# Graph network: node norm, linear message passes, gated message pass

A Trainium2 kernel in raw Bass, and a series of changes to it. Each change is traced through the code, then its result is given.

The kernel normalises 12500 node rows into feat, then runs linear passes and a gated pass over 400000 edges in 625 chunks of 640. In each pass GpSimd gathers source rows, VectorE builds one-hot windows of 64 columns, TensorE multiplies them into p_seg, and VectorE adds each window into sums. skewed emits the chunk stages of every engine but GpSimd as a software pipeline over 125 bodies of five chunks, with block stages for 100 nodes at larger skews, and left_blocks handles the remaining blocks after the rounds. Engines are ordered by counting semaphores, many primed with CREDIT = 5, so that free_at asks for an earlier use to be over and done_at for the current one. PSUM is full in both kinds of pass: five banks of p_seg and three of p_node, or four of p_edge and two each of p_seg and p_node.

## The inputs

The reference program's inputs, by name, type and shape:

~~~text
x: float32 [12500, 96]
src: int32 [400000]
dst: int32 [400000]
edge_attr_32: float32 [400000, 32]
L0_gnn_W0: float32 [2, 96, 96]
L0_gnn_b0: float32 [2, 96]
L0_gnn_W1: float32 [2, 96, 96]
L0_gnn_b1: float32 [2, 96]
L0_gnn_W2: float32 [2, 192, 96]
L0_gnn_b2: float32 [2, 96]
L1_gnn_mW1: float32 [128, 96]
L1_gnn_mb1: float32 [96]
L1_gnn_mW2: float32 [96, 96]
L1_gnn_mb2: float32 [96]
L1_gnn_gW1: float32 [128, 96]
L1_gnn_gb1: float32 [96]
L1_gnn_gW2: float32 [96, 1]
L1_gnn_gb2: float32 [1]
L1_gnn_uW1: float32 [192, 96]
L1_gnn_ub1: float32 [96]
L1_gnn_uW2: float32 [96, 96]
L1_gnn_ub2: float32 [96]
L1_gnn_ln_g: float32 [96]
L1_gnn_ln_b: float32 [96]
~~~

## The kernel

This version passes the check below. Parts that the changes do not touch are left out, as marked.

~~~python
import concourse.bass as bass
from concourse import mybir
from contextlib import ExitStack
F32 = mybir.dt.float32
I32 = mybir.dt.int32
ALU = mybir.AluOpType
ACT = mybir.ActivationFunctionType
AX = mybir.AxisListType
N, E, D, ED = 12500, 400000, 96, 32
D1 = D + 1
P = 128
EPS = 1e-5
UNROLL = 5
TILES = 5
CE = TILES * P
CHUNKS = E // CE
BODIES = CHUNKS // UNROLL
WIN_BITS = 6
WIN = 1 << WIN_BITS
ROUNDS_MAX = (N - 1) // WIN + 1
SCRATCH = N + WIN
NB = 100
BL = 5
GN = NB * BL
GROUPS = N // GN
GBODIES = GROUPS // UNROLL
# ... lines 27 to 31 left out
CREDIT = 5
def free_at(count, back):
    return count + (CREDIT + 1 - back)
def done_at(count):
    return count + (CREDIT + 1)
def skewed(eng, bodies, before, stages, blocks=(), blocks_before=None):
    most = max(skew for _, skew in [*stages, *blocks])
    peeled = max(1, -(-most // UNROLL))
    def place(first, k, skew):
        back = -(-max(skew - k, 0) // UNROLL)
        return (first - back if back else first), k - skew + UNROLL * back
    def emit(first, k, wanted):
        for stage, skew in blocks:
            j, kk = place(first, k, skew)
            if wanted(skew) and kk == 0 and not (isinstance(j, int) and j == bodies - 1):
                stage(j, j + blocks_before)
        for stage, skew in stages:
            if wanted(skew):
                body, kk = place(first, k, skew)
                total = body + before if before is not None else body
                stage(body * UNROLL + kk, kk, total * UNROLL + kk, total)
    for item in range(peeled * UNROLL):
        emit(item // UNROLL, item % UNROLL, lambda skew: item >= skew)
    with eng.Fori(peeled, bodies) as b:
        for k in range(UNROLL):
            emit(b, k, lambda skew: True)
    for item in range(most):
        emit(bodies + item // UNROLL, item % UNROLL, lambda skew: item < skew)
def gnn(nc, x, src, dst_tiles, dst_rows, edge_t, W0T, b0, W1T, b1, W2, b2, mW1, mb1, mW2T, mb2,
# ... lines 61 to 63 left out
    with ctx:
        def sb(name, shape, dt=F32):
            return ctx.enter_context(nc.sbuf_tensor(name, shape, dt))
# ... lines 67 to 99 left out
        def semaphores(own):
            used = []
            def name(n):
                used.append(nc.alloc_semaphore(name=n))
                return used[-1]
# ... lines 105 to 109 left out
        passed = ctx.enter_context(nc.semaphore("passed"))
        def hold(eng):
            eng.sem_inc(passed, 1)
        def node_rows(table, g):
            return table[bass.ds(g * GN, GN), :].rearrange("(b p) f -> p b f", p=NB)
        def columns(t, rows, g):
            return t[0:rows, bass.ds(g * GN, GN)]
        def over(col, width=D):
            return col.unsqueeze(2).broadcast_to([NB, BL, width])
        def node_norm_first():
            with ExitStack() as own:
                names, slots = semaphores(own)
                def ps(name, shape):
                    return own.enter_context(nc.psum_tensor(name, shape, F32))
                def tmp(name, shape, dt=F32):
                    return own.enter_context(nc.sbuf_tensor(name, shape, dt))
# ... lines 126 to 180 left out
                def _(sp):
                    sp.sem_inc(row_free, CREDIT)
                    def load(g, k, count, body):
                        sp.wait_ge(row_done, free_at(count, BACK5[k]))
                        sp.dma_start(xin[:, k, :, :], node_rows(x, g)).then_inc(x_ready[k], 16)
                    def store(g, k, count, body):
                        sp.wait_ge(row_done, done_at(count))
                        sp.dma_start(node_rows(rows_h, g), row[:, k, :, :]).then_inc(row_stored[k], 16)
                    def stored(g, k, count, body):
                        sp.wait_ge(row_stored[k], 16 * (body + 1))
                        sp.sem_inc(row_free, 1)
                    skewed(sp, GBODIES, None, [(load, 0), (store, 3), (stored, 4)])
                @block.gpsimd
                def _(pool):
                    pool.memset(ident[:, :], 0.0).then_inc(sel_set, 1)
                    pool.wait_ge(sel_set, 1)
                    pool.affine_select(out=ident[:, :], in_=ident[:, :], compare_op=ALU.not_equal,
                                       fill=1.0, base=0, pattern=[[-1, P]], channel_multiplier=1)\
                        .then_inc(sel_set, 1)
                    pool.iota(window_i[:, :], pattern=[[1, WIN]], base=0, channel_multiplier=0)\
                        .then_inc(iota_done, 1)
                    pool.iota(nodes_i[:, :], pattern=[[NB, BODIES]], base=0, channel_multiplier=0)\
                        .then_inc(nodes_done, 1)
                    pool.dma_start(dst_c, dst_rows).then_inc(dst_in, 16)
                    pool.dma_start(dst_i, dst_tiles).then_inc(tiles_in, 16)
                    pool.wait_ge(iota_done, 1)
                    pool.wait_ge(nodes_done, 1)
                    pool.memset(feat[D:D1, :], 1.0).then_inc(ones_done, 1)
                    pool.wait_ge(min_done, 2)
                    pool.dma_start(extents[0], lo[:, :]).then_inc(ext_out, 16)
                    pool.dma_start(extents[1], hi[:, :]).then_inc(ext_out, 16)
                    pool.wait_ge(ext_out, 32)
                    flat = extents.rearrange("a b u -> a (b u)")
                    pool.dma_start(starts[:, :], flat[0:1, :].partition_broadcast(P)).then_inc(ext_in, 16)
                    pool.dma_start(his, flat[1:2, :].partition_broadcast(P)).then_inc(ext_in, 16)
                    pool.wait_ge(ext_in, 32)
                    pool.wait_ge(ones_done, 1)
                @block.vector
                def _(dve):
                    dve.memset(last_row[:, :], 0.0).then_inc(consts, 1)
                    dve.memset(msg[:, :, :, D:D1], 1.0).then_inc(consts, 1)
                    dve.memset(eps_col[:, :], EPS).then_inc(consts, 1)
                    dve.wait_ge(consts, 3)
# ... lines 224 to 246 left out
                    def shifts(g, k, count, body):
# ... lines 248 to 251 left out
                        dve.scalar_tensor_tensor(out=shift[:, k, :], in0=mean_var[:, k, :, 0],
                                                 scalar=-1.0, in1=std[:, k, :], op0=ALU.mult,
                                                 op1=ALU.mult).then_inc(norm_done, 1)
                    def keep(g, k, count, body):
                        dve.wait_ge(turned, count + 1)
                        dve.tensor_copy(columns(feat, D, g), p_t[:, RING2[k], 0:GN])\
                            .then_inc(feat_done, 1)
                    skewed(dve, GBODIES, None, [(statistics, 0), (shifts, 1), (keep, 3)])
                    dve.wait_ge(ext_in, 32)
# ... lines 261 to 264 left out
                    dve.wait_ge(wide, 4)
                    dve.tensor_reduce(widest[:, 0:1], his, AX.X, ALU.max).then_inc(wide, 1)
                    dve.wait_ge(wide, 5)
                    dve.tensor_copy(widest_i[:, 0:1], widest[:, 0:1]).then_inc(wide, 1)
                    dve.wait_ge(wide, 6)
                    dve.tensor_scalar(widest_i[:, 1:2], widest_i[:, 0:1], WIN_BITS, None,
                                      ALU.arith_shift_right).then_inc(wide, 1)
                    dve.wait_ge(wide, 7)
                    dve.tensor_scalar(widest[:, 1:2], widest_i[:, 1:2], 1.0, None, ALU.add).then_inc(wide, 1)
                    dve.wait_ge(wide, 8)
                    dve.tensor_copy(rounds_i[:, :], widest[:, 1:2]).then_inc(wide, 1)
                    dve.tensor_scalar(rounds_w[:, :], widest[:, 1:2], float(WIN), None, ALU.mult)\
                        .then_inc(wide, 1)
                    dve.tensor_tensor(ahead[:, :].rearrange("p (b u) -> p b u", u=UNROLL),
                                      starts[:, :].rearrange("p (b u) -> p b u", u=UNROLL),
                                      nodes_f[:, :].unsqueeze(2).broadcast_to([P, BODIES, UNROLL]),
                                      ALU.subtract).then_inc(wide, 1)
                    dve.wait_ge(wide, 11)
                    dve.tensor_reduce(widest[:, 2:3], ahead[:, :], AX.X, ALU.min).then_inc(wide, 1)
                    dve.wait_ge(wide, 12)
                    dve.tensor_scalar(widest[:, 3:4], widest[:, 2:3], float(-NB), None, ALU.is_ge)\
                        .then_inc(wide, 1)
                    dve.tensor_scalar(widest[:, 4:5], widest[:, 1:2], 1.0, None, ALU.is_le).then_inc(wide, 1)
                    dve.wait_ge(wide, 14)
                    dve.tensor_tensor(widest[:, 5:6], widest[:, 3:4], widest[:, 4:5], ALU.mult)\
                        .then_inc(wide, 1)
                    dve.wait_ge(wide, 15)
# ... lines 292 to 295 left out
                    dve.tensor_scalar(widest[:, 6:7], widest[:, 5:6], float(-SCRATCH), float(SCRATCH),
                                      ALU.mult, ALU.add).then_inc(wide, 1)
                    dve.wait_ge(wide, 18)
                    dve.tensor_tensor(widest[:, 9:10], widest[:, 8:9], widest[:, 7:8], ALU.subtract)\
                        .then_inc(wide, 1)
                    dve.tensor_copy(first_left[:, :], widest[:, 7:8]).then_inc(wide, 1)
                    dve.tensor_scalar(nodes_f[:, :], nodes_f[:, :], widest[:, 6:7], None, ALU.max)\
                        .then_inc(wide, 1)
                    dve.wait_ge(wide, 21)
                    dve.tensor_copy(left_base[:, :], widest[:, 9:10]).then_inc(wide, 1)
                    dve.tensor_copy(block_at[:, :], nodes_f[0:1, :]).then_inc(wide, 1)
                    dve.wait_ge(wide, 23)
# ... lines 308 to 314 left out
                def _(act):
                    for to, of in loads:
                        act.dma_start(to, of).then_inc(w_in, 16)
                    act.sem_inc(std_done, CREDIT)
                    act.sem_inc(row_done, CREDIT)
                    act.wait_ge(consts, 4)
                    def root(g, k, count, body):
                        act.wait_ge(var_done, count + 1)
                        act.wait_ge(norm_done, free_at(count, BACK5[k]))
                        act.activation(std[:, k, :], mean_var[:, k, :, 1], ACT.Sqrt,
                                       bias=eps_col[:, :]).then_inc(std_done, 1)
                    def relu(g, k, count, body):
                        act.wait_ge(norm_done, done_at(count))
                        act.wait_ge(row_free, free_at(count, BACK5[k]))
                        for b in range(BL):
                            i = act.activation(row[:, k, b, :], xin[:, k, b, :], ACT.Relu,
                                               scale=std[:, k, b:b + 1], bias=shift[:, k, b:b + 1])
                        i.then_inc(row_done, 1)
                    skewed(act, GBODIES, None, [(root, 0), (relu, 1)])
                    act.wait_ge(w_in, 16 * len(loads))
                    act.mul(gb2_half[:, :], gb2_half[:, :], 0.5).then_inc(halved, 1)
                    act.wait_ge(w_mul, 1)
                    for n, to in enumerate((wa[:, 0, :], wa[:, 1, :], wb[:, 0, :], wb[:, 1, :], wu_sum[:, :])):
                        act.activation(to, p_w[:, n, 0:D], ACT.Copy).then_inc(w_out, 1)
                    act.wait_ge(w_out, 5)
                    act.wait_ge(halved, 1)
                @block.tensor
                def _(pe):
                    pe.wait_ge(sel_set, 2)
                    def turn(g, k, count, body):
                        pe.wait_ge(row_done, done_at(count))
                        pe.wait_ge(feat_done, free_at(count, BACK2[k]))
                        for b in range(BL):
                            i = pe.transpose(p_t[:, RING2[k], b * NB:(b + 1) * NB], row[:, k, b, :],
                                             ident[0:NB, 0:NB])
                        i.then_inc(turned, 1)
                    skewed(pe, GBODIES, None, [(turn, 0)])
                    pe.wait_ge(w_in, 16 * len(loads))
                    pe.wait_ge(consts, 4)
                    for i in range(2):
                        pe.matmul(p_w[:, i, 0:D], w1t[:, i, :], w2a[:, i, :], start=True, stop=False)
                        pe.matmul(p_w[:, i, 0:D], last_row[:, :], b2r[:, i, :], start=False, stop=True)
                        pe.matmul(p_w[:, 2 + i, 0:D], w0t[:, i, :], w2b[:, i, :], start=True, stop=True)
                    pe.matmul(p_w[:, 4, 0:D], mw2t[:, :], uw1b[:, :], start=True, stop=True).then_inc(w_mul, 1)
        def block_rows(table, j):
            return table[bass.ds(j * NB, NB), :]
        def rounds_of(eng):
            return eng.value_load(rounds_i[0:1, 0:1], min_val=1, max_val=ROUNDS_MAX)
        def left_blocks(eng, stages):
            left = eng.value_load(first_left[0:1, 0:1], min_val=0, max_val=BODIES - 1)
            base = eng.value_load(left_base[0:1, 0:1], min_val=0, max_val=ROUNDS_MAX * (BODIES - 1))
            with eng.Fori(left, BODIES) as j:
                for stage in stages:
                    stage(j, base + j)
        def columns_at(eng, reg, j):
            eng.reg_load(reg, block_at[0:1, bass.ds(j, 1)])
            return eng.snap(reg, min_val=0, max_val=SCRATCH)
        def load_index(sp, idx_ready, rows_used):
            def indices(chunk, k, count, body):
                sp.wait_ge(rows_used, free_at(count, BACK5[k]))
                sp.dma_start(idx[:, k, :], src[bass.ds(chunk, 1)].rearrange("c p t -> (c p) t"))\
                    .then_inc(idx_ready[k], 16)
            return indices
        def gathered_at(body):
            return body * (16 * TILES) + 16 * TILES
        def gather_rows(pool, table, width, pitch, idx_ready, gathered, free):
            rounds = rounds_of(pool)
            with pool.Fori(0, rounds) as r:
                with pool.Fori(0, BODIES) as b:
                    for k in range(UNROLL):
# ... lines 385 to 389 left out
                        for t in range(TILES):
                            pool.indirect_dma_start(
                                got[:, k, t * pitch:t * pitch + width], None, table,
                                bass.IndirectOffsetOnAxis(idx[:, k, t:t + 1], axis=0))\
                                .then_inc(gathered[k], 16)
        def one_hot(dve, chunk, k):
            rel = dst_rel[:, bass.ds(chunk * TILES, TILES)].unsqueeze(2).broadcast_to([P, TILES, WIN])
            cols = window[:, :].unsqueeze(1).broadcast_to([P, TILES, WIN])
            return dve.tensor_tensor(hot[:, k, :, :], rel, cols, ALU.is_equal)
        def add_window(dve, chunk, p_seg_slot, start_reg):
            dve.reg_load(start_reg, start_i[0:1, bass.ds(chunk, 1)])
            start = dve.snap(start_reg, min_val=0, max_val=N)
            where = sums[0:D1, bass.ds(start, WIN)]
            return dve.tensor_tensor(where, where, p_seg_slot, ALU.add)
        def move_windows(dve, moved, r):
            dve.tensor_scalar(dst_rel[:, :], dst_rel[:, :], float(-WIN), None, ALU.add).then_inc(moved, 1)
            dve.tensor_scalar(start_f[:, :], start_f[:, :], float(WIN), None, ALU.add).then_inc(moved, 1)
            dve.wait_ge(moved, r * 3 + 2)
            dve.tensor_scalar(start_i[:, :], start_f[:, :], float(N), None, ALU.min).then_inc(moved, 1)
            dve.wait_ge(moved, r * 3 + 3)
            hold(dve)
        def restore_windows(dve, back):
            dve.tensor_scalar(dst_rel[:, :], dst_rel[:, :], rounds_w[:, 0:1], None, ALU.add).then_inc(back, 1)
            dve.tensor_copy(start_f[:, :], start0[:, :]).then_inc(back, 1)
            dve.tensor_copy(start_i[:, :], start0[:, :]).then_inc(back, 1)
            dve.wait_ge(back, 3)
        def linear_pass(name, layer, table, last):
            with ExitStack() as own:
                names, slots = semaphores(own)
                def tmp(n, shape):
                    return own.enter_context(nc.sbuf_tensor(name + n, shape, F32))
                p_seg = own.enter_context(nc.psum_tensor(name + "seg", [D1, 5, 512], F32))
                p_node = own.enter_context(nc.psum_tensor(name + "node", [P, 3, 512], F32))
# ... lines 423 to 451 left out
                def _(sp):
                    sp.sem_inc(row_free, CREDIT)
                    if last:
                        sp.sem_inc(mid_free, CREDIT)
                    rounds = rounds_of(sp)
                    def load(j, done):
                        sp.wait_ge(mid_done, free_at(done, 1))
                        sp.dma_start(x_row[:, :], block_rows(x, j)).then_inc(x_ready, 16)
                    def store_mid(j, done):
                        sp.wait_ge(mid_done, done_at(done))
                        sp.dma_start(block_rows(x_mid, j), mid[:, :]).then_inc(mid_stored, 16)
                    def mid_is_stored(j, done):
                        sp.wait_ge(mid_stored, done * 16 + 16)
                        sp.sem_inc(mid_free, 1)
                    def store_x1(j, done):
                        sp.wait_ge(row_done, done_at(done))
                        sp.dma_start(block_rows(rows_x1, j), row[:, :]).then_inc(row_stored, 16)
                    def store_pre(j, done):
                        sp.wait_ge(pre_kept, done_at(done))
                        sp.dma_start(block_rows(rows_p, j), pre_row[:, :]).then_inc(row_stored, 16)
                    def row_is_stored(j, done):
                        sp.wait_ge(row_stored, done * 16 + 16)
                        sp.sem_inc(row_free, 1)
                    if last:
                        blocks = [(load, 16), (store_mid, 20), (mid_is_stored, 21), (store_pre, 22),
                                  (row_is_stored, 23)]
                    else:
                        blocks = [(store_x1, 19), (row_is_stored, 20)]
                    with sp.Fori(0, rounds) as r:
                        skewed(sp, BODIES, r * BODIES, [(load_index(sp, idx_ready, seg_done), 0)],
                               blocks, r * (BODIES - 1))
                    left_blocks(sp, [stage for stage, _ in blocks])
                @block.gpsimd
                def _(pool):
                    gather_rows(pool, table, D, D1, idx_ready, gathered, seg_done)
                @block.tensor
                def _(pe):
                    pe.sem_inc(seg_done, CREDIT)
                    pe.sem_inc(y_done, CREDIT)
                    pe.sem_inc(turned, CREDIT)
                    if last:
                        pe.sem_inc(pre_done, CREDIT)
                        pe.wait_ge(ones_set, 1)
                        hold(pe)
                    rounds = rounds_of(pe)
                    at_reg = pe.alloc_register(name + "pe_at")
                    pe.wait_ge(zeroed, 1)
                    hold(pe)
                    def project(j, done):
                        at = columns_at(pe, at_reg, j)
                        pe.wait_ge(y_t_done, free_at(done, 1))
                        pe.wait_ge(feat_done, free_at(done, 1))
                        hold(pe)
                        pe.matmul(p_proj, wa[:, layer, :], feat[:, bass.ds(at, NB)], start=True, stop=False)
                        pe.matmul(p_proj, wb[:, layer, :], sums[0:D1, bass.ds(at, NB)], start=False,
                                  stop=True).then_inc(proj_done, 1)
                    def to_rows(j, done):
                        pe.wait_ge(y_t_done, done_at(done))
                        pe.wait_ge(y_used, free_at(done, 1))
                        pe.transpose(p_y, y_t[:, :], ident[0:D, 0:D]).then_inc(y_done, 1)
                    def turn(j, done):
                        pe.wait_ge(row_done, done_at(done))
                        pe.wait_ge(feat_done, free_at(done, 1))
                        if last:
                            pe.wait_ge(pre_kept, free_at(done, 1))
                        pe.transpose(p_turn, row[:, :], ident[0:NB, 0:NB]).then_inc(turned, 1)
                    def make_table(j, done):
                        pe.wait_ge(feat_done, done_at(done))
                        pe.wait_ge(turned_kept, done + 1)
                        pe.matmul(p_pre, turned_s[:, :], w_pre[:, :], start=True, stop=True)\
                            .then_inc(pre_done, 1)
                    with pe.Fori(0, rounds) as r:
                        def segment(chunk, k, count, body):
                            pe.wait_ge(gathered[k], gathered_at(body))
                            pe.wait_ge(hot_done, count + 1)
                            pe.wait_ge(added, free_at(count, BACK5[k]))
                            for t in range(TILES):
                                i = pe.matmul(p_seg[:, k, 0:WIN], rows_of(k)[:, t, :], hot[:, k, t, :],
                                              start=t == 0, stop=t == TILES - 1)
                            i.then_inc(seg_done, 1)
                        def project_within(j, done):
                            pe.wait_ge(added, (r * BODIES + j) * UNROLL + (2 * UNROLL + CREDIT))
                            hold(pe)
                            project(j, done)
                        blocks = ([(make_table, 16)] if last else []) \
                            + [(turn, 15), (to_rows, 12), (project_within, 11)]
                        skewed(pe, BODIES, r * BODIES, [(segment, 0)], blocks, r * (BODIES - 1))
                    pe.wait_ge(added, rounds * CHUNKS + CREDIT)
                    hold(pe)
                    left_blocks(pe,
                                [project, to_rows, turn] + ([make_table] if last else []))
                @block.scalar
                def _(act):
                    act.sem_inc(y_t_done, CREDIT)
                    act.sem_inc(std_done, CREDIT)
                    act.sem_inc(feat_done, CREDIT)
                    if last:
                        act.sem_inc(std2_done, CREDIT)
                        act.sem_inc(pre_kept, CREDIT)
                        act.sem_inc(row_done, CREDIT)
                    rounds = rounds_of(act)
                    at_reg = act.alloc_register(name + "act_at")
                    def copy_y(j, done):
                        act.wait_ge(proj_done, done + 1)
                        act.wait_ge(y_done, free_at(done, 1))
                        act.activation(y_t[:, :], p_proj, ACT.Copy).then_inc(y_t_done, 1)
                    def root(j, done):
                        act.wait_ge(var_done, done + 1)
                        act.wait_ge(y_used, free_at(done, 1))
                        act.activation(std[:, :], mean_var[:, 1:2], ACT.Sqrt, scale=D / (D - 1))\
                            .then_inc(std_done, 1)
                    def root2(j, done):
                        act.wait_ge(var2_done, done + 1)
                        act.wait_ge(row_done, free_at(done, 1))
                        act.activation(std2[:, :], mean_var2[:, 1:2], ACT.Sqrt, bias=eps_col[:, :])\
                            .then_inc(std2_done, 1)
                    def relu(j, done):
                        act.wait_ge(norm_done, done_at(done))
                        act.wait_ge(turned, free_at(done, 1))
                        act.activation(row[:, :], mid[:, :], ACT.Relu, scale=std2[:, 0:1],
                                       bias=shift[:, 0:1]).then_inc(row_done, 1)
                    def keep(j, done):
                        at = columns_at(act, at_reg, j)
                        act.wait_ge(turned, done_at(done))
                        if last:
                            act.wait_ge(pre_done, free_at(done, 1))
                            act.activation(turned_s[0:D, :], p_turn, ACT.Copy).then_inc(turned_kept, 1)
                        act.activation(feat[0:D, bass.ds(at, NB)], p_turn, ACT.Copy)\
                            .then_inc(feat_done, 1)
                    def keep_pre(j, done):
                        act.wait_ge(pre_done, done_at(done))
                        act.wait_ge(row_free, free_at(done, 1))
                        act.activation(pre_row[:, :], p_pre, ACT.Copy).then_inc(pre_kept, 1)
                    chain = [copy_y, root, root2, relu, keep, keep_pre] if last else [copy_y, root, keep]
                    with act.Fori(0, rounds) as r:
                        with act.Fori(0, BODIES - 1) as b:
                            for stage in chain:
                                stage(b, r * (BODIES - 1) + b)
                    left_blocks(act, chain)
                @block.vector
                def _(dve):
                    dve.sem_inc(added, CREDIT)
                    rounds = rounds_of(dve)
                    start_reg = dve.alloc_register(name + "start")
                    for k in range(5):
# ... lines 597 to 648 left out
                    with dve.Fori(0, rounds) as r:
# ... lines 650 to 652 left out
                        def add(chunk, k, count, body):
                            dve.wait_ge(seg_done, done_at(count))
                            dve.wait_ge(added, free_at(count, 1))
                            hold(dve)
                            add_window(dve, chunk, p_seg[:, k, 0:WIN], start_reg).then_inc(added, 1)
                        skewed(dve, BODIES, r * BODIES, [(hots, 0), (add, 1)], chain[::-1],
                               r * (BODIES - 1))
                        move_windows(dve, moved, r)
                    restore_windows(dve, back)
                    dve.wait_ge(added, rounds * CHUNKS + CREDIT)
                    hold(dve)
                    left_blocks(dve, [stage for stage, _ in chain])
        def gated_pass(name, table):
            with ExitStack() as own:
                names, slots = semaphores(own)
                def tmp(n, shape):
                    return own.enter_context(nc.sbuf_tensor(name + n, shape, F32))
                p_edge = own.enter_context(nc.psum_tensor(name + "edge", [P, 2, 2, 512], F32))
                p_seg = own.enter_context(nc.psum_tensor(name + "seg", [D1, 2, 512], F32))
                p_node = own.enter_context(nc.psum_tensor(name + "node", [P, 2, 512], F32))
# ... lines 673 to 692 left out
                def _(sp):
                    sp.sem_inc(out_free, CREDIT)
                    rounds = rounds_of(sp)
                    def attributes(chunk, k, count, body):
                        sp.wait_ge(edge_done, free_at(count, BACK5[k]))
                        sp.dma_start(edge[:, k, :], edge_t[:, bass.ds(chunk * CE, CE)])\
                            .then_inc(edge_ready[k], 16)
                    def load(j, done):
                        sp.wait_ge(out_done, free_at(done, 1))
                        sp.dma_start(x_row[:, :], block_rows(x_mid, j)).then_inc(x_ready, 16)
                    def store(j, done):
                        sp.wait_ge(out_done, done_at(done))
                        sp.dma_start(block_rows(out, j), row[:, :]).then_inc(out_stored, 16)
                    def is_stored(j, done):
                        sp.wait_ge(out_stored, done * 16 + 16)
                        sp.sem_inc(out_free, 1)
                    with sp.Fori(0, rounds) as r:
                        skewed(sp, BODIES, r * BODIES,
                               [(load_index(sp, idx_ready, pre_done), 0), (attributes, 0)],
                               [(load, 18), (store, 23), (is_stored, 24)], r * (BODIES - 1))
                    left_blocks(sp, [load, store, is_stored])
                @block.gpsimd
                def _(pool):
                    gather_rows(pool, table, 2 * D, 2 * D, idx_ready, gathered, z_done)
                @block.tensor
                def _(pe):
                    pe.sem_inc(seg_done, CREDIT)
                    pe.sem_inc(edge_done, CREDIT)
                    pe.sem_inc(down_done, CREDIT)
                    pe.sem_inc(y_done, CREDIT)
                    rounds = rounds_of(pe)
                    at_reg = pe.alloc_register(name + "at")
                    def up(j, done):
                        at = columns_at(pe, at_reg, j)
                        pe.wait_ge(hidden_done, free_at(done, 1))
                        hold(pe)
                        pe.matmul(p_hidden, wu_self[:, :], feat[:, bass.ds(at, NB)], start=True, stop=False)
                        pe.matmul(p_hidden, wu_sum[:, :], sums[0:D1, bass.ds(at, NB)], start=False,
                                  stop=True).then_inc(up_done, 1)
                    def down(j, done):
                        at = columns_at(pe, at_reg, j)
                        pe.wait_ge(hidden_done, done_at(done))
                        pe.wait_ge(upd_done, free_at(done, 1))
                        pe.wait_ge(cent_done, free_at(done, 1))
                        hold(pe)
                        pe.matmul(p_upd, uw2[:, :], hidden[:, :], start=True, stop=False)
                        pe.matmul(p_upd, ident[0:D, 0:D], feat[0:D, bass.ds(at, NB)], start=False,
                                  stop=True).then_inc(down_done, 1)
                    def to_rows(j, done):
                        pe.wait_ge(upd_done, done_at(done))
                        pe.transpose(p_y, upd[:, :], ident[0:D, 0:D]).then_inc(y_done, 1)
                    with pe.Fori(0, rounds) as r:
                        def edges(chunk, k, count, body):
                            pe.wait_ge(edge_ready[k], body * 16 + 16)
                            pe.wait_ge(pre_done, free_at(count, BACK2[k]))
                            for t in range(4):
                                pe.matmul(p_edge[:, RING2[k], t // 2, t % 2 * 2 * D:(t % 2 + 1) * 2 * D],
                                          edge[:, k, t * P:(t + 1) * P], w_edge[:, :],
                                          start=True, stop=True)
                            for half in range(2):
                                i = pe.matmul(p_edge[:, RING2[k], half, 4 * D:5 * D],
                                              edge[:, k, 4 * P:5 * P],
                                              w_edge[:, half * D:(half + 1) * D], start=True, stop=True)
                            i.then_inc(edge_done, 1)
                        def segment(chunk, k, count, body):
                            pe.wait_ge(msg_done, count + 1)
                            pe.wait_ge(hot_done, count + 1)
                            pe.wait_ge(added, free_at(count, BACK2[k]))
                            for t in range(TILES):
                                i = pe.matmul(p_seg[:, RING2[k], 0:WIN], msg[:, k, t, :], hot[:, k, t, :],
                                              start=t == 0, stop=t == TILES - 1)
                            i.then_inc(seg_done, 1)
                        def up_within(j, done):
                            pe.wait_ge(added, (r * BODIES + j) * UNROLL + (2 * UNROLL + CREDIT))
                            hold(pe)
                            up(j, done)
                        skewed(pe, BODIES, r * BODIES, [(edges, 0), (segment, 3)],
                               [(to_rows, 15), (down, 14), (up_within, 13)], r * (BODIES - 1))
                    pe.wait_ge(added, rounds * CHUNKS + CREDIT)
                    hold(pe)
                    left_blocks(pe, [up, down, to_rows])
                @block.scalar
                def _(act):
                    act.sem_inc(hidden_done, CREDIT)
                    act.sem_inc(upd_done, CREDIT)
                    act.sem_inc(std_done, CREDIT)
                    rounds = rounds_of(act)
                    def gelu(j, done):
                        act.wait_ge(up_done, done + 1)
                        act.wait_ge(down_done, free_at(done, 1))
                        act.activation(hidden[:, :], p_hidden, ACT.Gelu).then_inc(hidden_done, 1)
                    def copy_upd(j, done):
                        act.wait_ge(down_done, done_at(done))
                        act.wait_ge(y_done, free_at(done, 1))
                        act.activation(upd[:, :], p_upd, ACT.Identity, bias=ub2_col[:, :])\
                            .then_inc(upd_done, 1)
                    def root(j, done):
                        act.wait_ge(var_done, done + 1)
                        act.wait_ge(out_done, free_at(done, 1))
                        act.activation(std[:, :], mean_var[:, 1:2], ACT.Sqrt, bias=eps_col[:, :])\
                            .then_inc(std_done, 1)
                    with act.Fori(0, rounds) as r:
                        def gelus(chunk, k, count, body):
                            act.wait_ge(pre_done, done_at(count))
                            act.activation(halves(k)[:, :, 1, :], halves(k)[:, :, 1, :], ACT.Gelu)\
                                .then_inc(gelu_done, 1)
                            act.wait_ge(seg_done, free_at(count, BACK5[k]))
                            act.activation(msg[:, k, :, 0:D], halves(k)[:, :, 0, :], ACT.Gelu)\
                                .then_inc(msg_done, 1)
                        def tanh(chunk, k, count, body):
                            act.wait_ge(z_done, done_at(count))
                            act.activation(gate[:, k, :], zz[:, k, :], ACT.Tanh, scale=0.5,
                                           bias=gb2_half[:, :]).then_inc(tanh_done, 1)
                        skewed(act, BODIES, r * BODIES, [(gelus, 0), (tanh, 1)],
                               [(root, 16), (copy_upd, 14), (gelu, 13)], r * (BODIES - 1))
                    left_blocks(act, [gelu, copy_upd, root])
                @block.vector
                def _(dve):
                    dve.sem_inc(pre_done, CREDIT)
                    dve.sem_inc(z_done, CREDIT)
                    dve.sem_inc(added, CREDIT)
# ... lines 814 to 819 left out
                    hold(dve)
                    def centre(j, done):
                        dve.wait_ge(y_done, done_at(done))
                        dve.wait_ge(std_done, free_at(done, 1))
# ... lines 824 to 832 left out
                        dve.scalar_tensor_tensor(out=cent[:, :], in0=p_y, scalar=mean_var[:, 0:1],
                                                 in1=lng_row[:, :], op0=ALU.subtract, op1=ALU.mult)\
                            .then_inc(cent_done, 1)
                    def finish(j, done):
                        dve.wait_ge(std_done, done_at(done))
                        dve.reciprocal(std[:, :], std[:, :]).then_inc(rstd_done, 1)
                        dve.wait_ge(rstd_done, done + 1)
                        dve.wait_ge(cent_done, done_at(done))
                        dve.wait_ge(base_done, done + 1)
                        dve.wait_ge(out_free, free_at(done, 1))
# ... lines 843 to 846 left out
                    with dve.Fori(0, rounds) as r:
                        def pre(chunk, k, count, body):
                            dve.wait_ge(gathered[k], gathered_at(body))
                            dve.wait_ge(edge_done, done_at(count))
# ... lines 851 to 853 left out
                            dve.tensor_tensor(one, one, p_edge[:, RING2[k], :, 4 * D:5 * D], ALU.add)\
                                .then_inc(pre_done, 1)
                        def gate_sums(chunk, k, count, body):
                            dve.wait_ge(gelu_done, count + 1)
                            dve.wait_ge(msg_done, count + 1)
# ... lines 859 to 863 left out
                            i.then_inc(z_done, 1)
                        def gated_hots(chunk, k, count, body):
                            dve.wait_ge(seg_done, free_at(count, BACK5[k]))
                            one_hot(dve, chunk, k).then_inc(eq_done, 1)
                            dve.wait_ge(tanh_done, count + 1)
                            dve.tensor_scalar(gate[:, k, :], gate[:, k, :], 0.5, 0.5, ALU.mult,
                                              ALU.add).then_inc(gate_done, 1)
                            dve.wait_ge(eq_done, count + 1)
                            dve.wait_ge(gate_done, count + 1)
                            dve.tensor_tensor(hot[:, k, :, :], hot[:, k, :, :],
                                              gate[:, k, :].unsqueeze(2).broadcast_to([P, TILES, WIN]),
                                              ALU.mult).then_inc(hot_done, 1)
                        def add(chunk, k, count, body):
                            dve.wait_ge(seg_done, done_at(count))
                            dve.wait_ge(added, free_at(count, 1))
                            hold(dve)
                            add_window(dve, chunk, p_seg[:, RING2[k], 0:WIN], start_reg).then_inc(added, 1)
                        skewed(dve, BODIES, r * BODIES,
                               [(pre, 0), (gate_sums, 1), (gated_hots, 2), (add, 3)],
                               [(finish, 17), (centre, 15)], r * (BODIES - 1))
                        move_windows(dve, moved, r)
                    restore_windows(dve, back)
                    dve.wait_ge(added, rounds * CHUNKS + CREDIT)
                    hold(dve)
                    left_blocks(dve, [centre, finish])
        node_norm_first()
# ... lines 890 to 892 left out
def kernel(**inputs):
# ... lines 894 to 915 left out
    for name, value in laid.items():
        value = np.ascontiguousarray(value)
        arrays[f"in_{name}"] = value
        args.append(nc.dram_tensor(f"in_{name}", value.shape, mybir.dt.from_np(value.dtype),
                                   kind="ExternalInput").ap())
    args.append(nc.dram_tensor("out", (N, D), F32, kind="ExternalOutput").ap())
    for name, shape in (("rows_h", (N, D)), ("rows_x1", (N, D)), ("rows_p", (N, 2 * D)),
                        ("x_mid", (N, D)), ("extents", (2, BODIES, UNROLL))):
        args.append(nc.dram_tensor(name, shape, F32, kind="Internal").ap())
# ... lines 925 to 928 left out
~~~

## The check

Each version is built for the chip and then run in the instruction-level simulator with its race detector on. The run must end, and the outputs must be finite and agree with the reference within bounds. A version can fail by a data race (a PSUM bank conflict among them), a semaphore race, a deadlock, NaN or inf, wrong values, a read of memory that it has not written, or a refusal by the build. The simulator fills memory that was never written with NaN and refuses most reads of bytes that still belong to an earlier tile.

## Change 1, to the kernel above

~~~diff
--- before.py
+++ after.py
@@ -512,12 +512,10 @@
                     def turn(j, done):
                         pe.wait_ge(row_done, done_at(done))
                         pe.wait_ge(feat_done, free_at(done, 1))
-                        if last:
-                            pe.wait_ge(pre_kept, free_at(done, 1))
                         pe.transpose(p_turn, row[:, :], ident[0:NB, 0:NB]).then_inc(turned, 1)
                     def make_table(j, done):
-                        pe.wait_ge(feat_done, done_at(done))
                         pe.wait_ge(turned_kept, done + 1)
+                        pe.wait_ge(pre_kept, free_at(done, 1))
                         pe.matmul(p_pre, turned_s[:, :], w_pre[:, :], start=True, stop=True)\
                             .then_inc(pre_done, 1)
                     with pe.Fori(0, rounds) as r:
~~~

In linear_pass, the wait on pre_kept moves from turn to make_table, and make_table no longer waits on feat_done. Two things are to be checked: whether make_table's matmul into p_pre stays clear of keep's last read of p_turn in any PSUM bank they share, and whether turn's transpose into p_turn stays clear of keep_pre's read of p_pre in the same way.

p_seg has five banks and p_node `[P, 3, 512]` the other three, so p_proj, p_y, p_turn and p_pre lie in three banks. In the kernel above make_table waits on feat_done and turn on pre_kept, neither of which brings that instruction its data; those waits mark p_turn and p_pre as the pair in one bank.

keep reads p_turn twice: into turned_s, raising turned_kept, then into feat, raising feat_done. make_table now asks for turned_kept at done + 1 and for pre_kept at done + 5, the previous block's keep_pre. Both counts are there when the first copy ends, so the matmul writes p_pre while ScalarE's second copy reads p_turn. The Trainium skill's page "PSUM — Partial Sum Buffer" calls that a collision even on disjoint bytes. Nothing orders the two.

turn waits for row_done at done + 6, its own block's relu. In chain the previous block's keep_pre stands before that relu, and the same page states that ScalarE's queue is strict FIFO. This second place holds; the race is at make_table.

Verdict: it fails with a data race.

Result: the version failed with a data race.

~~~text
PsumBankConflict: PSUM bank conflict (core 0): PE WRITE(l1_node) and the earlier Activation READ(l1_node) both use PSUM bank 7, partitions 0-31, and nothing orders them: the earlier instruction is Activation instruction #568 and engine PE is only synchronized with Activation instructions through #567. Two engines may not access one 2048-byte PSUM bank within the same 32-partition quadrant at the same time, reads included and whether or not their bytes overlap (here partitions 0-95 on Activation and 0-99 on PE): the bank is one single-ported RAM per partition and the hardware does not arbitrate. On trn2 the NEFF runs to completion and NRT reports TRAINIUM_NC_ERROR_TYPE_PSUM_COLLISION (NRT_EXEC_COMPLETED_WITH_ERR, code 1004), a colliding read can return corrupted data and a colliding Activation or DVE write is mostly dropped; measured for every pairing of a PE write, an Activation read or write and a DVE read or write in one block, clean across quadrants and across banks. Order the two with a semaphore wait, or put them on different banks. (neuron-cc's scheduler fences such pairs, in a pass concourse does not run; Tile serializes the accesses to each PSUM bank.)
[cut]
~~~

## Change 2, to the kernel above

This one passes the check and is taken as given; a later change starts from it.

~~~diff
--- before.py
+++ after.py
@@ -877,7 +877,7 @@
                             dve.wait_ge(seg_done, done_at(count))
                             dve.wait_ge(added, free_at(count, 1))
                             hold(dve)
-                            add_window(dve, chunk, p_seg[:, RING2[k], 0:WIN], start_reg).then_inc(added, 1)
+                            add_window(dve, chunk, p_seg[0:D1, RING2[k], 0:WIN], start_reg).then_inc(added, 1)
                         skewed(dve, BODIES, r * BODIES,
                                [(pre, 0), (gate_sums, 1), (gated_hots, 2), (add, 3)],
                                [(finish, 17), (centre, 15)], r * (BODIES - 1))
~~~

## Change 3, on top of change 2

~~~diff
--- before.py
+++ after.py
@@ -733,13 +733,13 @@
                         at = columns_at(pe, at_reg, j)
                         pe.wait_ge(hidden_done, done_at(done))
                         pe.wait_ge(upd_done, free_at(done, 1))
-                        pe.wait_ge(cent_done, free_at(done, 1))
                         hold(pe)
                         pe.matmul(p_upd, uw2[:, :], hidden[:, :], start=True, stop=False)
                         pe.matmul(p_upd, ident[0:D, 0:D], feat[0:D, bass.ds(at, NB)], start=False,
                                   stop=True).then_inc(down_done, 1)
                     def to_rows(j, done):
                         pe.wait_ge(upd_done, done_at(done))
+                        pe.wait_ge(cent_done, free_at(done, 1))
                         pe.transpose(p_y, upd[:, :], ident[0:D, 0:D]).then_inc(y_done, 1)
                     with pe.Fori(0, rounds) as r:
                         def edges(chunk, k, count, body):
@@ -759,7 +759,7 @@
                             pe.wait_ge(hot_done, count + 1)
                             pe.wait_ge(added, free_at(count, BACK2[k]))
                             for t in range(TILES):
-                                i = pe.matmul(p_seg[:, RING2[k], 0:WIN], msg[:, k, t, :], hot[:, k, t, :],
+                                i = pe.matmul(p_seg[0:D1, RING2[k], 0:WIN], msg[:, k, t, :], hot[:, k, t, :],
                                               start=t == 0, stop=t == TILES - 1)
                             i.then_inc(seg_done, 1)
                         def up_within(j, done):
~~~

In gated_pass, the wait on cent_done moves from down to to_rows, and segment's matmul names partitions 0:D1 of p_seg. Two things are to be checked: whether down's matmuls into p_upd stay clear of centre's read of p_y in any PSUM bank they share, and whether to_rows overwrites p_y only after centre has read the previous block.

p_edge takes four banks, p_seg two and p_node two, so p_hidden, p_upd and p_y lie in two. down does not use cent; in the version it starts from, its cent_done wait kept p_upd's write off the bank where centre reads p_y. Inside a round, up_within(j + 1) needs chunk 5j + 14 added, which VectorE does at item 5j + 17, behind centre(j) at 5j + 15.

After the last round this cover ends. centre(123) stands at item 630 and the add of chunk 624 at 627, so `pe.wait_ge(added, rounds * CHUNKS + CREDIT)` can pass first. The first left block's down waits on hidden_done and upd_done. Through ScalarE these reach back to root(123), which waits on var_done, whereas centre's read of p_y raises cent_done. TensorE thus writes p_upd while VectorE reads p_y in one bank, which the Trainium skill's page "PSUM — Partial Sum Buffer" forbids.

to_rows asks for cent_done at done + 5, one below finish's done + 6, so the previous read precedes its overwrite. That place holds; down races.

Verdict: it fails with a data race.

Result: the version failed with a data race.

~~~text
PsumBankConflict: PSUM bank conflict (core 0): PE WRITE(g_node) and the earlier DVE READ(g_node) both use PSUM bank 7, partitions 0-31, and nothing orders them: the earlier instruction is DVE instruction #15126 and engine PE is only synchronized with DVE instructions through #15125. Two engines may not access one 2048-byte PSUM bank within the same 32-partition quadrant at the same time, reads included and whether or not their bytes overlap (here partitions 0-99 on DVE and 0-95 on PE): the bank is one single-ported RAM per partition and the hardware does not arbitrate. On trn2 the NEFF runs to completion and NRT reports TRAINIUM_NC_ERROR_TYPE_PSUM_COLLISION (NRT_EXEC_COMPLETED_WITH_ERR, code 1004), a colliding read can return corrupted data and a colliding Activation or DVE write is mostly dropped; measured for every pairing of a PE write, an Activation read or write and a DVE read or write in one block, clean across quadrants and across banks. Order the two with a semaphore wait, or put them on different banks. (neuron-cc's scheduler fences such pairs, in a pass concourse does not run; Tile serializes the accesses to each PSUM bank.)
[cut]
~~~

## Change 4, to the kernel above

~~~diff
--- before.py
+++ after.py
@@ -709,7 +709,7 @@
                     with sp.Fori(0, rounds) as r:
                         skewed(sp, BODIES, r * BODIES,
                                [(load_index(sp, idx_ready, pre_done), 0), (attributes, 0)],
-                               [(load, 18), (store, 23), (is_stored, 24)], r * (BODIES - 1))
+                               [(load, 21), (store, 26), (is_stored, 27)], r * (BODIES - 1))
                     left_blocks(sp, [load, store, is_stored])
                 @block.gpsimd
                 def _(pool):
@@ -767,7 +767,7 @@
                             hold(pe)
                             up(j, done)
                         skewed(pe, BODIES, r * BODIES, [(edges, 0), (segment, 3)],
-                               [(to_rows, 15), (down, 14), (up_within, 13)], r * (BODIES - 1))
+                               [(to_rows, 18), (down, 16), (up_within, 14)], r * (BODIES - 1))
                     pe.wait_ge(added, rounds * CHUNKS + CREDIT)
                     hold(pe)
                     left_blocks(pe, [up, down, to_rows])
@@ -804,7 +804,7 @@
                             act.activation(gate[:, k, :], zz[:, k, :], ACT.Tanh, scale=0.5,
                                            bias=gb2_half[:, :]).then_inc(tanh_done, 1)
                         skewed(act, BODIES, r * BODIES, [(gelus, 0), (tanh, 1)],
-                               [(root, 16), (copy_upd, 14), (gelu, 13)], r * (BODIES - 1))
+                               [(root, 19), (copy_upd, 16), (gelu, 14)], r * (BODIES - 1))
                     left_blocks(act, [gelu, copy_upd, root])
                 @block.vector
                 def _(dve):
@@ -880,7 +880,7 @@
                             add_window(dve, chunk, p_seg[:, RING2[k], 0:WIN], start_reg).then_inc(added, 1)
                         skewed(dve, BODIES, r * BODIES,
                                [(pre, 0), (gate_sums, 1), (gated_hots, 2), (add, 3)],
-                               [(finish, 17), (centre, 15)], r * (BODIES - 1))
+                               [(finish, 20), (centre, 18)], r * (BODIES - 1))
                         move_windows(dve, moved, r)
                     restore_windows(dve, back)
                     dve.wait_ge(added, rounds * CHUNKS + CREDIT)
~~~

The change gives the block stages of gated_pass larger skews on the sync, tensor, scalar and vector engines. Two things are to be checked: whether every wait in the shifted stages can be met by work that the other engines issue without waiting on it in turn, and whether skewed still emits each block stage once per block with a matching done count.

A block stage of skew s runs for block j at item 5j + s, ahead of that item's chunk stages. On TensorE up_within(j), item 5j + 14, needs chunk 5j + 9 added, VectorE item 5j + 12. down(j), 5j + 16, needs gelu(j) at 5j + 14, copy_upd(j - 1) at 5j + 11 and centre(j - 1) at 5j + 13. to_rows(j), 5j + 18, needs copy_upd(j) at 5j + 16. In the lines printed, gelu, copy_upd and centre wait on the TensorE stage that opens their own item, and otherwise one block back. root(j), 5j + 19, follows centre(j). finish(j), 5j + 20, needs root(j) and is_stored(j - 1), sync item 5j + 22, which sync reaches once chunk 5j + 16 frees its slot of five in idx and edge. On sync, load(j) at 5j + 21 and store(j) at 5j + 26 need finish at 5j + 15 and 5j + 20. Every wait printed here rests on work issued earlier, so no circle closes.

In place, kk is 0 only at k = s mod 5. Peeled items take item >= skew, the tail item < skew, and `j == bodies - 1` drops block 124. Each engine therefore emits blocks 0 to 123 once per round, with done = j + r * 124.

Verdict: it passes the check.

Result: the version passed the check.
